# A change to a kernel

A Trainium2 kernel in raw Bass. Each change is traced through the code before it is run; then its result is given, and at the end why.

## The inputs

The reference program's inputs, by name, type and shape:

~~~text
x: float32 [16, 256, 256]
cond_512: float32 [16, 128]
L0_cond_k_aff_w: float32 [256, 128]
L0_cond_k_aff_b: float32 [256]
L0_cond_k_w: float32 [256, 256]
L0_cond_k_b: float32 [256]
L0_cond_o_aff_w: float32 [256, 128]
L0_cond_o_aff_b: float32 [256]
L0_cond_o_w: float32 [256, 256]
L0_cond_o_b: float32 [256]
L1_cond_weight: float32 [256, 256]
L1_cond_bias: float32 [256]
L1_cond_affine_w: float32 [256, 128]
L1_cond_affine_b: float32 [256]
L2_cond_down_project: float32 [256, 64]
L2_cond_down_gamma: float32 [128, 64]
L2_cond_down_beta: float32 [128, 64]
L2_cond_up_project: float32 [64, 256]
L2_cond_up_gamma: float32 [128, 256]
L2_cond_up_beta: float32 [128, 256]
L3_cond_W_dec: float32 [128, 7710]
L3_cond_b_dec: float32 [7710]
L3_cond_V: float32 [30, 256]
~~~

## The kernel

This version passes the check below. Parts that the changes do not touch are left out, as marked.

~~~python
from collections import namedtuple
from contextlib import ExitStack
import concourse.bass as bass
from concourse import mybir
ALU = mybir.AluOpType
ACT = mybir.ActivationFunctionType
AX_X = mybir.AxisListType.X
F32 = mybir.dt.float32
BF16 = mybir.dt.bfloat16
P = 128
LAYERS = 3
NEG = -1e30
EPS = 1e-8
# ... lines 14 to 16 left out
Step = namedtuple("Step", "i par uses")
def following(s):
    return Step(s.i + 1, 1 - s.par, s.uses + s.par)
# ... lines 20 to 27 left out
def cond_resid_kernel(nc, x, cond, ka_w, ka_b, k_w, k_b, oa_w, oa_b, o_w, o_b, w1, b1, la_w, la_b,
                      down, dgamma, dbeta, up, ugamma, ubeta, w_dec, b_dec, v_mat, out):
    B, N, F = x.shape
    S = cond.shape[1]
    H = 16
    D = F // H
    KC = F // P
    RANK = v_mat.shape[0]
    HID = down.shape[1]
    NB = 2
    T = NB * N
    STEPS = B // NB
    Q = T // P
# ... lines 41 to 43 left out
    GC = G // CH
    GAIN = 1.0 / float(S) ** 0.5
    PLACED = len(LEFT_PARTS) + len(RIGHT_PARTS)
    NDEC = w_dec.shape[1]
    UCH = 16
    assert (B, N, F, S, D, KC, XT * H) == (16, 256, 256, P, 16, 2, P) and NDEC == (F + 1) * RANK
    x_rows = x.rearrange("b n f -> (b n) f")
    out_rows = out.rearrange("b n f -> (b n) f")
    rows_dram = nc.dram_tensor("rows_dram", (B, 2 * HID + 2 * F), F32, kind="Internal").ap()
    u_dram = nc.dram_tensor("u_dram", (B, UCH * 512), F32, kind="Internal").ap()
    keys_dram = nc.dram_tensor("keys_dram", (2, 4, H, 2, D, G), F32, kind="Internal").ap()
    with ExitStack() as ctx:
        def sb(name, shape, dt=F32):
            return ctx.enter_context(nc.sbuf_tensor(name, shape, dt))
        def sem(name):
            return ctx.enter_context(nc.semaphore(name))
        ident = sb("ident", [P, P])
        cond_t = sb("cond_t", [P, 32])
        table_a = sb("table_a", [P, STEPS, 8])
        table_c = sb("table_c", [P, STEPS, 17])
        cur_a = sb("cur_a", [P, 8])
        cur_c = sb("cur_c", [P, 2, 17])
        w_t = sb("w_t", [P, LAYERS, KC, F])
        down_sb = sb("down_sb", [P, KC, HID])
        up_pad = sb("up_pad", [P, NB, F])
        v_pad = sb("v_pad", [P, NB, F])
        u_all = sb("u_all", [P, B, KC, RANK])
        biases = sb("biases", [P, 9, KC])
        eps_t = sb("eps_t", [P, 96])
        b_dec_t = sb("b_dec_t", [P, KC, RANK])
        ybias = sb("ybias", [P, STEPS])
        b_dec_c = sb("b_dec_c", [P, 1])
        mask = sb("mask", [P, 2, T], BF16)
        style = sb("style", [P, 6, B])
        style2 = sb("style2", [P, 6, B])
        x_in = sb("x_in", [P, 2, Q, F])
# ... lines 80 to 88 left out
        diag = sb("diag", [P, 2, GC, P])
# ... lines 90 to 101 left out
        w_mod = [sb(f"w_mod{n}", [P, NB, KC, F]) for n in range(LAYERS)]
# ... lines 103 to 109 left out
        raw_w = raw[:, 0:1536].rearrange("p (l k f) -> p l k f", l=LAYERS, k=KC)
        w_sq = raw[:, 1536:3072].rearrange("p (l k f) -> p l k f", l=LAYERS, k=KC)
        raw_a = raw[:, 3072:3840].rearrange("p (l k s) -> p l k s", l=LAYERS, k=KC)
        raw_c = raw[:, 3840:3968]
        aff_t = z[:, :, :, :].rearrange("p a g c -> p (a g c)")[:, 0:768].rearrange("p (l f) -> p l f", l=LAYERS)
        gb = x3[:, :, :].rearrange("p k t -> p (k t)")
        gamma_beta = gb[:, 0:640]
        row_sb = z_t[:, :, :, :].rearrange("p a g c -> p (a g c)")[:, 0:640]
        o_w_perm = y[:, :, :].rearrange("p k t -> p (k t)")[:, 0:512].rearrange("p (o c i) -> p o c i", o=KC, c=KC)
        w_dec_sb = gram[:, 1].rearrange("p a h t -> p (a h t)").bitcast(F32)[:, 0:NDEC]
        u_sb = o_rows[:, :, :, :].rearrange("p h x g -> p (h x g)").rearrange("p (k n) -> p k n", n=512)
        psum = ctx.enter_context(nc.psum_tensor("psum", [P, 8, 512], F32))
# ... lines 122 to 129 stand in the diff
        st_u = sem("st_u")
        ld_u = sem("ld_u")
# ... lines 132 to 138 left out
        ident_1 = sem("ident_1")
        pads_done = sem("pads_done")
        mask_base = sem("mask_base")
        mask_done = sem("mask_done")
        ld_mask = [sem(f"ld_mask{p}") for p in range(2)]
# ... lines 144 to 149 stand in the diff
        su_rows = sem("su_rows")
        su_rows_ev = sem("su_rows_ev")
        su_st = sem("su_st")
        su_dem = sem("su_dem")
        su_var = sem("su_var")
        su_sqrt = sem("su_sqrt")
        su_tab = sem("su_tab")
        su_u = sem("su_u")
        su_u_ev = sem("su_u_ev")
        su_o0 = sem("su_o0")
        su_uadd = sem("su_uadd")
        cur_a_set = sem("cur_a_set")
        wk_done = sem("wk_done")
# ... lines 163 to 199 left out
        y3_done = sem("y3_done")
        c6_mm = sem("c6_mm")
# ... lines 202 to 208 stand in the diff
            body(Step(0, 0, 0), "XSB")
            body(Step(1, 1, 0), "XKSBC")
            with eng.Fori(0, (STEPS - 4) // 2) as m:
                body(Step(2 * m + 2, 0, m + 1), "XKSBC")
                body(Step(2 * m + 3, 1, m + 1), "XKSBC")
            body(Step(STEPS - 2, 0, STEPS // 2 - 1), "KSBC")
            body(Step(STEPS - 1, 1, STEPS // 2 - 1), "BC")
            body(Step(STEPS, 0, STEPS // 2), "C")
        @block.sync
# ... lines 218 to 255 stand in the diff
                        sp.dma_start(dst, u_sb[32 * c:32 * c + B, :, :]).then_inc(st_u, 16)
                    else:
# ... lines 258 to 263 stand in the diff
                        src = u_dram[:, c * P * RANK:(c + 1) * P * RANK].rearrange("b (p k) -> p b k", k=RANK)
                        sp.dma_start(u_all[:, :, c, :], src).then_inc(ld_u, 16)
                    for b in range(NB):
                        src = u_dram.rearrange("(s b) n -> b n s", b=NB)[b][F * RANK:(F + 1) * RANK, :]
                        sp.dma_start(ybias[64 * b:64 * b + RANK, :], src).then_inc(ld_u, 16)
            def gates(s):
                used, first = held(sp, 2 * s.i, NB * s.i)
                rows = rows_dram[bass.ds(first, NB), :]
                wait(sp, gate_mul, used)
                sp.dma_start(down_row[:, :, :, :].rearrange("p b a h -> p b (a h)"),
                             rows[:, 0:2 * HID].unsqueeze(0).to_broadcast([P, NB, 2 * HID])).then_inc(ld_gate, 16)
                gamma, beta = rows[:, 2 * HID:2 * HID + F], rows[:, 2 * HID + F:2 * HID + 2 * F]
                sp.dma_start(up_row[:, :], gamma.unsqueeze(1).to_broadcast([NB, HID, F])).then_inc(ld_gate, 16)
                for b in range(NB):
                    sp.dma_start(beta_pad[HID * b:HID * (b + 1), b, :], beta[b:b + 1, :].to_broadcast([HID, F]))\
                        .then_inc(ld_gate, 16)
            def mask_rows(par):
                for side in range(2):
                    sp.dma_start(gram[96:98, par, side],
                                 mask[96:98, side, :].unsqueeze(1).to_broadcast([2, H, T]))\
                        .then_inc(ld_mask[par], 16)
# ... lines 285 to 294 stand in the diff
                    mask_rows(1)
                for c, done in (("h", h_done), ("m", m_done), ("l", l_done)):
                    sp.wait_ge(done, split)
                    for side, order in enumerate((LEFT_PARTS, RIGHT_PARTS)):
                        for g, o in enumerate(order):
# ... lines 300 to 305 stand in the diff
                    .then_inc(ld_keys[a.par], 16)
            def load_x(a):
                first, used = held(sp, a.i * T, 2 * (a.i - 1))
                rows = x_rows[bass.ds(first, T), :].rearrange("(q p) f -> p q f", p=P)
                wait(sp, xt_mm, used)
                sp.dma_start(x_in[:, a.par], rows).then_inc(ld_x[a.par], 16)
            def body(s, stages):
# ... lines 313 to 316 left out
                if "B" in stages:
                    sp.wait_ge(o_ev, CH * (s.i + 1))
                    for t in range(CH):
                        sp.dma_start(o_t[:, :, t].rearrange("p k x g -> p k (x g)"),
                                     o_rows[32 * t:32 * t + D].rearrange("p h x g -> p h (x g)")).then_inc(ld_o, 16)
                    gates(s)
                if "C" in stages:
                    c = preceding(s)
                    first, ready = held(sp, c.i * T, 2 * (c.i + 1))
# ... lines 326 to 337 stand in the diff
        @block.gpsimd
        def _(pool):
            pool.memset(ident[:, :], 0.0).then_inc(ident_0, 1)
            pool.wait_ge(ident_0, 1)
            pool.affine_select(out=ident[:, :], in_=ident[:, :], compare_op=ALU.not_equal, fill=1.0,
                               base=0, pattern=[[-1, P]], channel_multiplier=1).then_inc(ident_1, 1)
            pool.memset(cond_t[:, :], 0.0).then_inc(pads_done, 1)
            pool.memset(v_pad[:, :, :], 0.0).then_inc(pads_done, 1)
            pool.memset(b_dec_c[:, :], 0.0).then_inc(pads_done, 1)
            pool.memset(ybias[:, :], 0.0).then_inc(pads_done, 1)
            pool.memset(u_pad[:, :, :, :], 0.0).then_inc(pads_done, 1)
            pool.memset(beta_pad[:, :, :], 0.0).then_inc(pads_done, 1)
            pool.memset(up_pad[:, :, :], 0.0).then_inc(pads_done, 1)
            left, right = (mask[96:98, side, :].rearrange("p (t g) -> p t g", t=2) for side in range(2))
            pool.wait_ge(pads_done, 7)
            pool.memset(left, 1.0).then_inc(mask_base, 1)
            pool.memset(right, 0.0).then_inc(mask_base, 1)
            pool.wait_ge(mask_base, 2)
# ... lines 356 to 364 stand in the diff
                b = n % 2
                pool.tensor_tensor(z[:, b], z[:, b], row_inv[:, b, :].unsqueeze(2).to_broadcast([P, GC, 32]),
                                   ALU.mult).then_inc(norm_done, 1)
            def residue(a):
                pool.wait_ge(h_done, a.i + 1)
                wait(pool, l_done, a.i)
                pool.tensor_tensor(rest[:, :, :], keys[:, :, :], part["h"][:, :, :], ALU.subtract)\
                    .then_inc(r1_done, 1)
            def modulate(n, c, col, done):
                styles = cur_c[:, c.par, col:col + 4].rearrange("p (k b) -> p b k", b=NB)
                pool.tensor_tensor(w_mod[n][:, :, :, :], w_t[:, n].unsqueeze(1).to_broadcast([P, NB, KC, F]),
                                   styles.unsqueeze(3).to_broadcast([P, NB, KC, F]), ALU.mult).then_inc(done, 1)
            def modulate_low_rank(c):
# ... lines 378 to 386 left out
                for b in range(NB):
                    beta = down_row[:, b, 1, :].unsqueeze(1).to_broadcast([P, KC, HID])
                    mul = pool.tensor_tensor(w_down[:, b], w_down[:, b], beta, ALU.add)
                mul.then_inc(gate_mul, 1)
                pool.tensor_tensor(w_up_pad[:, :, :], w_up_pad[:, :, :], beta_pad[:, :, :], ALU.add)\
                    .then_inc(gate_mul, 1)
            def body(s, stages):
                c = preceding(s)
# ... lines 395 to 403 stand in the diff
                                       b_dec_t[:, :, :].rearrange("p c k -> p (c k)").unsqueeze(1)
                                       .to_broadcast([P, B, KC * RANK]).rearrange("p b (c k) -> p b c k", c=KC),
                                       ALU.add).then_inc(su_uadd, 1)
                if "C" in stages:
                    modulate_low_rank(c)
# ... lines 409 to 438 stand in the diff
                wait(act, res_done, 2 * a.i)
# ... lines 440 to 446 stand in the diff
                    act.wait_ge(r1_done, a.i)
                    act.wait_ge(h_done, a.i)
                act.wait_ge(cur_a_set, a.i + 1)
                for c in range(KC):
                    act.wait_ge(k_mm, 2 * a.i + c + 1)
                    for b in range(NB):
                        t = slice(N * b, N * (b + 1))
                        act.activation(keys[:, c, t], pa[:, c, t], ACT.Identity, bias=biases[:, 3, c:c + 1],
                                       scale=cur_a[:, 4 + 2 * c + b:5 + 2 * c + b]).then_inc(keys_ev, 1)
            def exponent(s, n):
                act.wait_ge(z_done, CH * s.i + n + 1)
                b = n % 2
                act.activation(z[:, b], z[:, b], ACT.Exp, scale=D ** -0.5).then_inc(exp_done, 1)
            def spread_diagonal(s, n):
                act.wait_ge(zt_done, CH * s.i + n + 1)
                wait(act, av_mm, CH * s.i + n - 1)
                if isinstance(s.i, int) and s.i == 0 and n == 0:
                    act.wait_ge(diag_zero, 1)
                b = n % 2
                for q in range(4):
                    r = slice(32 * q, 32 * q + 32)
                    act.activation(diag[r, b, :, r], z_t[r, b], ACT.Copy).then_inc(diag_done, 1)
            def body(s, stages):
# ... lines 470 to 481 stand in the diff
                    for o in range(KC):
                        act.wait_ge(c2_mm, 2 * c.i + o + 1)
                        for b in range(NB):
                            t = slice(N * b, N * (b + 1))
                            k = 12 + 2 * o + b
                            act.activation(y[:, o, t], pc[:, o, t], ACT.Identity, bias=biases[:, 5, o:o + 1],
# ... lines 488 to 501 left out
                if "X" in stages:
                    x_evacuate(following(following(s)))
                if "C" in stages:
                    wait(act, st_out, 16 * c.i)
                    for o in range(2):
                        act.wait_ge(c7_mm, 2 * c.i + o + 1)
                        act.activation(out_sb[:, 2 * o:2 * o + 2, :].rearrange("p q f -> p (q f)"), pc[:, o, :],
# ... lines 509 to 557 stand in the diff
                dve.wait_ge(cur_a_set, a.i + 1)
                wait(dve, k_mm, 2 * a.i)
                for b in range(NB):
                    for c in range(KC):
                        dve.tensor_scalar(w_mod[0][:, b, c, :], w_t[:, 0, c, :],
                                          cur_a[:, 2 * c + b:2 * c + b + 1], None, ALU.mult).then_inc(wk_done, 1)
# ... lines 564 to 568 left out
            def split_high(a):
                dve.wait_ge(keys_ev, 4 * (a.i + 1))
                if not (isinstance(a.i, int) and a.i == 0):
                    before = preceding(a)
                    dve.wait_ge(ld_gram[before.par], 16 * PLACED * (before.uses + 1))
                dve.tensor_copy(part["h"][:, :, :], keys[:, :, :]).then_inc(h_done, 1)
            def split_low(a):
                dve.wait_ge(r1_done, a.i + 1)
                dve.tensor_copy(part["m"][:, :, :], rest[:, :, :]).then_inc(m_done, 1)
                dve.wait_ge(m_done, a.i + 1)
                dve.tensor_tensor(part["l"][:, :, :], rest[:, :, :], part["m"][:, :, :], ALU.subtract)\
                    .then_inc(l_done, 1)
# ... lines 581 to 590 left out
            def row_sums(s, n):
                k = CH * s.i + n
                b = n % 2
                dve.wait_ge(exp_done, k + 1)
                dve.tensor_reduce(row_sum[:, b, :], z[:, b], AX_X, ALU.add).then_inc(sum_done, 1)
                dve.wait_ge(sum_done, k + 1)
                wait(dve, norm_done, k - 1)
                dve.reciprocal(row_inv[:, b, :], row_sum[:, b, :]).then_inc(inv_done, 1)
            def transpose(s, n):
                k = CH * s.i + n
                b = n % 2
                dve.wait_ge(norm_done, k + 1)
                wait(dve, diag_done, 4 * (k - 1))
                dve.transpose(z_t[:, b].rearrange("p g j -> p (g j)"), z[:, b].rearrange("p g j -> p (g j)"))\
                    .then_inc(zt_done, 1)
            def o_evacuate(s, n):
# ... lines 607 to 612 left out
                src = psum[:, OB + n % 2, :].rearrange("p (r q h) -> p r q h", r=4, q=4)
                dst = o_rows[:, :, :, n * 4:n * 4 + 4].rearrange("p h (t q) r -> p r q (h t)", t=2)
                dve.tensor_copy(dst, src).then_inc(o_ev, 1)
            def add_l0(c, o):
                dve.wait_ge(c1_mm, 2 * c.i + o + 1)
                for b in range(NB):
                    t = slice(N * b, N * (b + 1))
                    k = 4 + 2 * o + b
                    last = dve.scalar_tensor_tensor(x1[:, o, t], pc[:, o, t], cur_c[:, c.par, k:k + 1],
                                                    x_res[:, c.par, o, t], ALU.mult, ALU.add)
                last.then_inc(x1_done, 1)
            def clip(c, o):
                dve.wait_ge(c2_ev, 4 * c.i + 2 * o + 2)
                dve.tensor_scalar(y[:, o, :], y[:, o, :], -CLAMP, CLAMP, ALU.max, ALU.min).then_inc(clip_done, 1)
# ... lines 627 to 644 stand in the diff
                    row_sums(s, 3)
                if "K" in stages:
# ... lines 647 to 655 stand in the diff
                    clip(c, 1)
                    for o in range(KC):
                        dve.wait_ge(clip_done, 2 * c.i + o + 1)
                        dve.tensor_tensor(x2[:, o, :], y[:, o, :], x1[:, o, :], ALU.add).then_inc(x2_done, 1)
# ... lines 660 to 668 stand in the diff
                    dve.tensor_copy(cur_c[:, s.par], table_c[:, s.i, :]).then_inc(cur_c_set, 1)
                    o_evacuate(s, 2)
                if "C" in stages:
                    wait(dve, c7_mm, 2 * c.i)
                    for o in range(KC):
                        dve.wait_ge(c4_mm, 2 * c.i + o + 1)
                        dve.scalar_tensor_tensor(x3[:, o, :], x2[:, o, :], 2.0, pc[:, o, :], ALU.mult, ALU.add)\
# ... lines 676 to 685 left out
                if "C" in stages:
                    for o in range(KC):
                        dve.wait_ge(c6_mm, 2 * c.i + o + 1)
                        dve.tensor_tensor(x3[:, o, :], pc[:, o, :], x3[:, o, :], ALU.add).then_inc(x4_done, 1)
                if "S" in stages:
# ... lines 691 to 710 stand in the diff
            keep_x(following(first))
            split_high(following(first))
            split_low(following(first))
            steps(dve, body)
# ... lines 715 to 755 stand in the diff
                for c in range(KC):
                    for q in range(Q):
                        last = nc.tensor.transpose(pa[:, c, q * P:(q + 1) * P],
                                                   x_in[:, a.par, q, c * P:(c + 1) * P], ident[:, :])
                    last.then_inc(xt_mm, 1)
            def project_keys(a):
                pe.wait_ge(xt_ev, a.i + 1)
                pe.wait_ge(wk_done, 4 * (a.i + 1))
                for o in range(KC):
                    for b in range(NB):
                        for c in range(KC):
# ... lines 767 to 786 stand in the diff
                    grp = (g // 4) * GC + n * 4 + g % 4
                    for q in range(4):
                        last = mm(psum[32 * q:32 * q + 32, SC + n % 2, 32 * g:32 * g + 32],
                                  left[:, :, q * G + grp], right[:, :, q * G + grp],
                                  start=True, stop=True)
                last.then_inc(g_mm, 1)
            def values(s, n):
                if n == 0:
                    pe.wait_ge(ld_keys[s.par], 16 * (s.uses + 1))
                    if isinstance(s.i, int) and s.i == 0:
                        pe.wait_ge(su_o0, 1)
# ... lines 798 to 800 left out
                for r in range(4):
                    for c in range(4):
                        last = mm(psum[32 * c:32 * c + D, OB + n % 2, P * r:P * (r + 1)],
# ... lines 804 to 817 left out
            def layer1(c):
                pe.wait_ge(x1_done, 2 * (c.i + 1))
                pe.wait_ge(w1_done, c.i + 1)
                for o in range(KC):
                    for b in range(NB):
                        for k in range(KC):
                            last = mm(pc[:, o, N * b:N * (b + 1)], w_mod[2][:, b, k, o * P:(o + 1) * P],
                                      x1[:, k, N * b:N * (b + 1)], start=(k == 0), stop=(k == KC - 1))
                    last.then_inc(c2_mm, 1)
            def low_rank_in(w, src, done):
                for k in range(KC):
                    for b in range(NB):
                        last = mm(pc[64 * b:64 * b + 64, 0, 0:N], w[:, b, k, :], src[:, k, N * b:N * (b + 1)],
                                  start=(k == 0), stop=(k == KC - 1))
                last.then_inc(done, 1)
            def low_rank_out(w, src, done):
                for o in range(KC):
                    for b in range(NB):
                        last = mm(pc[:, o, N * b:N * (b + 1)], w[:, b, o * P:(o + 1) * P], src[:, :],
                                  start=True, stop=True)
                    last.then_inc(done, 1)
# ... lines 839 to 851 stand in the diff
                    values(s, 0)
                    values(s, 1)
# ... lines 854 to 877 left out
                if rest:
                    pe.wait_ge(x4_done, 2 * (c.i + 1))
                    for o in range(2):
                        for q in range(2 * o, 2 * o + 2):
                            for k in range(KC):
                                at = (q % 2) * F + k * P
                                last = nc.tensor.transpose(pc[:, o, at:at + P], x3[:, k, q * P:(q + 1) * P],
                                                           ident[:, :])
                        last.then_inc(c7_mm, 1)
# ... lines 887 to 897 stand in the diff
_INS = ['x', 'cond_512', 'L0_cond_k_aff_w', 'L0_cond_k_aff_b', 'L0_cond_k_w', 'L0_cond_k_b', 'L0_cond_o_aff_w',
        'L0_cond_o_aff_b', 'L0_cond_o_w', 'L0_cond_o_b', 'L1_cond_weight', 'L1_cond_bias', 'L1_cond_affine_w',
# ... lines 900 to 913 left out
    for i, (shape, dtype) in enumerate(_OUTS):
# ... lines 915 to 920 left out
~~~

## The check

Each version is built for the chip and then run in the instruction-level simulator with its race detector on. The run must end, and the outputs must be finite and agree with the reference within bounds. A version can fail by a data race, a semaphore race, a deadlock, NaN or inf, wrong values, a read of memory that it has not written, or a refusal by the build. The simulator fills memory that was never written with NaN and refuses most reads of bytes that still belong to an earlier tile. The race detector takes semaphore waits and drains, with what follows from them, as order. Queue order serves between TensorE's matmuls and transposes, except in the row-tile case below; on another engine it does not order a compute instruction's write after an earlier compute instruction's read, whatever the distance. It also counts as data races, when nothing orders them, two engines on one PSUM bank and 32-partition quadrant, reads included; two matmuls from different row tiles of one tiling mode into one bank and quadrant; and two Pool instructions in which different Q7 cores both read or both write the same 16 partitions, the cores being counted from each operand's start partition. A wait on an engine's compute instruction covers its earlier compute instructions. Most reads of SBUF or PSUM bytes last written under another tensor's name are refused, padding included.

## Change 1, to the kernel above

~~~diff
--- before.py
+++ after.py
@@ -122,8 +122,12 @@
         SC, OB, PA, PC = 0, 2, 4, 6
         pa = psum[:, PA:PA + 2, :]
         pc = psum[:, PC:PC + 2, :]
+        ld_k = sem("ld_k")
         ld_w = sem("ld_w")
-        ld_dec = sem("ld_dec")
+        ld_g = sem("ld_g")
+        ld_wdec = sem("ld_wdec")
+        ld_pads = sem("ld_pads")
+        ld_bias_k = sem("ld_bias_k")
         ld_bias = sem("ld_bias")
         ld_x = [sem(f"ld_x{p}") for p in range(2)]
         st_rows = sem("st_rows")
@@ -144,6 +148,7 @@
         diag_zero = sem("diag_zero")
         su_perm = sem("su_perm")
         su_t = sem("su_t")
+        su_aff = sem("su_aff")
         su_ev = sem("su_ev")
         su_sq = sem("su_sq")
         su_style = sem("su_style")
@@ -202,7 +207,13 @@
         x4_done = sem("x4_done")
         c7_mm = sem("c7_mm")
         out_ev = sem("out_ev")
+        W_BANK = (2, 3, 6)
+        DEM = (slice(0, 2 * B), slice(2 * B, 6 * B))
         block = ctx.enter_context(nc.Block())
+        def bias_column(v, c, permuted):
+            if permuted:
+                return v.rearrange("(a c d) -> c d a", a=H // 2, c=KC)[c]
+            return v.rearrange("(c p) -> c p", c=KC)[c]
         def perm(ap):
             return ap.rearrange("p (a c d) -> p c d a", a=H // 2, c=KC)
         def steps(eng, body):
@@ -218,38 +229,25 @@
         def _(sp):
             def load(dst, src, s):
                 sp.dma_start(dst, src).then_inc(s, 16)
+            load(raw_c[0:B, :], cond, ld_k)
+            load(raw_a[:, 0], ka_w.rearrange("(k p) s -> p k s", p=P), ld_k)
+            for c in range(KC):
+                load(raw_w[:, 0, c], k_w.rearrange("(a c d) i -> c d a i", a=H // 2, c=KC)[c], ld_k)
+            load(x_in[:, 0], x_rows[0:T, :].rearrange("(q p) f -> p q f", p=P), ld_x[0])
             with nc.allow_non_contiguous_dma(reason="bias columns"):
-                load(raw_c[0:B, :], cond, ld_w)
-                for n, w in enumerate((ka_w, oa_w, la_w)):
-                    load(raw_a[:, n], w.rearrange("(k p) s -> p k s", p=P), ld_w)
-                for c in range(KC):
-                    load(raw_w[:, 0, c], k_w.rearrange("(a c d) i -> c d a i", a=H // 2, c=KC)[c], ld_w)
-                for n, w in ((1, o_w), (2, w1)):
-                    load(raw_w[:, n], w.rearrange("(k p) i -> p k i", p=P), ld_w)
-                load(x_in[:, 0], x_rows[0:T, :].rearrange("(q p) f -> p q f", p=P), ld_x[0])
-                for n, (v, permuted) in enumerate(((ka_b, False), (oa_b, True), (la_b, False),
-                                                   (k_b, True), (o_b, False), (b1, False))):
+                for n, v, permuted in ((0, ka_b, False), (3, k_b, True)):
                     for c in range(KC):
-                        if permuted:
-                            src = v.rearrange("(a c d) -> c d a", a=H // 2, c=KC)[c]
-                        else:
-                            src = v.rearrange("(c p) -> c p", c=KC)[c]
-                        load(biases[:, n, c:c + 1], src, ld_bias)
-                load(down_sb[:, :, :], down.rearrange("(k p) h -> p k h", p=P), ld_w)
-                for n, (w, o) in enumerate(((dgamma, 0), (dbeta, HID), (ugamma, 2 * HID), (ubeta, 2 * HID + F))):
-                    load(gamma_beta[:, o:o + w.shape[1]], w, ld_w)
-                load(w_dec_sb, w_dec, ld_dec)
-                for c in range(KC):
-                    load(b_dec_t[:, c, :], b_dec[c * P * RANK:(c + 1) * P * RANK].rearrange("(p k) -> p k", k=RANK), ld_dec)
-                sp.wait_ge(pads_done, 7)
-                for b in range(NB):
-                    load(up_pad[HID * b:HID * (b + 1), b, :], up, ld_dec)
-                    load(v_pad[64 * b:64 * b + RANK, b, :], v_mat, ld_dec)
-                    load(b_dec_c[64 * b:64 * b + RANK, :], b_dec[F * RANK:(F + 1) * RANK].rearrange("(k o) -> k o", o=1), ld_dec)
-                sp.wait_ge(su_rows_ev, 2)
-                sp.dma_start(rows_dram, row_sb[0:B, :]).then_inc(st_rows, 16)
+                        load(biases[:, n, c:c + 1], bias_column(v, c, permuted), ld_bias_k)
+            for n, w in ((1, oa_w), (2, la_w)):
+                load(raw_a[:, n], w.rearrange("(k p) s -> p k s", p=P), ld_w)
+            for n, w in ((1, o_w), (2, w1)):
+                load(raw_w[:, n], w.rearrange("(k p) i -> p k i", p=P), ld_w)
+            load(w_dec_sb, w_dec, ld_wdec)
+            for w, o in ((dgamma, 0), (dbeta, HID), (ugamma, 2 * HID), (ubeta, 2 * HID + F)):
+                load(gamma_beta[:, o:o + w.shape[1]], w, ld_g)
+            load(down_sb[:, :, :], down.rearrange("(k p) h -> p k h", p=P), ld_g)
             def decoder_out():
-                sp.wait_ge(su_u_ev, 3)
+                sp.wait_ge(su_u_ev, 4)
                 for c in range(4):
                     dst = u_dram.rearrange("b (k c n) -> c b k n", c=4, n=512)[c]
                     if c < 3:
@@ -258,6 +256,7 @@
                         sp.dma_start(dst[:, 0:3, :], u_sb[96:96 + B, 0:3, :]).then_inc(st_u, 16)
                         last = NDEC - (UCH - 1) * 512
                         sp.dma_start(dst[:, 3, 0:last], u_sb[96:96 + B, 3, 0:last]).then_inc(st_u, 16)
+            def decoder_in():
                 sp.wait_ge(st_u, 16 * 5)
                 with nc.allow_non_contiguous_dma(reason="bias columns"):
                     for c in range(KC):
@@ -285,10 +284,12 @@
             def spread(a):
                 evacuated, read, split, stored = held(sp, 4 * (a.i + 1), CH * (a.i - 1), a.i + 1, 64 * (a.uses + 1))
                 sp.wait_ge(keys_ev, evacuated)
-                for q in range(4):
+                def store_keys(q):
                     sp.dma_start(keys_dram[a.par, q].rearrange("j t d g -> d (j t) g"),
                                  keys[:, :, :].rearrange("p b (t q g) -> p (b t) q g", t=2, q=4)[:, :, q, :])\
                         .then_inc(st_keys[a.par], 16)
+                store_keys(0)
+                store_keys(1)
                 wait(sp, g_mm, read)
                 if isinstance(a.i, int) and a.i == 1:
                     sp.wait_ge(su_u, UCH)
@@ -300,6 +301,9 @@
                             if o == c:
                                 sp.dma_start(gram[16 * g:16 * g + 16, a.par, side, :, :], part[c][:, :, :])\
                                     .then_inc(ld_gram[a.par], 16)
+                    if c == "m":
+                        store_keys(2)
+                        store_keys(3)
                 sp.wait_ge(st_keys[a.par], stored)
                 wait(sp, av_mm, read)
                 sp.dma_start(keys_v[:, a.par, :, :], keys_dram[a.par].rearrange("q j t d g -> (q j t) d g"))\
@@ -326,12 +330,15 @@
                     rows = out_rows[bass.ds(first, T), :].rearrange("(q p) f -> p q f", p=P)
                     sp.wait_ge(out_ev, ready)
                     sp.dma_start(rows, out_sb[:, :, :]).then_inc(st_out, 16)
+            load_x(Step(1, 1, 0))
             sp.wait_ge(mask_done, 2)
             mask_rows(0)
-            load_x(Step(1, 1, 0))
             spread(Step(0, 0, 0))
+            sp.wait_ge(su_rows_ev, 2)
+            sp.dma_start(rows_dram, row_sb[0:B, :]).then_inc(st_rows, 16)
             decoder_out()
             spread(Step(1, 1, 0))
+            decoder_in()
             sp.wait_ge(st_rows, 16)
             steps(sp, body)
             sp.wait_ge(st_out, 16 * STEPS)
@@ -356,9 +363,20 @@
             for ap, fill in ((left, 0.0), (right, NEG)):
                 pool.affine_select(out=ap, in_=ap, compare_op=ALU.is_equal, fill=fill, base=0,
                                    pattern=[[-1, 2], [0, N]], channel_multiplier=1).then_inc(mask_done, 1)
-            pool.wait_ge(mask_done, 2)
-            pool.wait_ge(su_dem, 1)
-            pool.memset(diag[:, :, :, :], 0.0).then_inc(diag_zero, 1)
+            with nc.allow_non_contiguous_dma(reason="bias columns"):
+                for n, v, permuted in ((4, o_b, False), (1, oa_b, True), (2, la_b, False), (5, b1, False)):
+                    for c in range(KC):
+                        pool.dma_start(biases[:, n, c:c + 1], bias_column(v, c, permuted)).then_inc(ld_bias, 16)
+                pool.wait_ge(pads_done, 7)
+                for b in range(NB):
+                    pool.dma_start(up_pad[HID * b:HID * (b + 1), b, :], up).then_inc(ld_pads, 16)
+                    pool.dma_start(v_pad[64 * b:64 * b + RANK, b, :], v_mat).then_inc(ld_pads, 16)
+                    pool.dma_start(b_dec_c[64 * b:64 * b + RANK, :],
+                                   b_dec[F * RANK:(F + 1) * RANK].rearrange("(k o) -> k o", o=1))\
+                        .then_inc(ld_pads, 16)
+                for c in range(KC):
+                    pool.dma_start(b_dec_t[:, c, :], b_dec[c * P * RANK:(c + 1) * P * RANK]
+                                   .rearrange("(p k) -> p k", k=RANK)).then_inc(ld_pads, 16)
             def normalise(s, n):
                 pool.wait_ge(inv_done, CH * s.i + n + 1)
                 pool.wait_ge(exp_done, CH * s.i + n + 1)
@@ -395,9 +413,11 @@
                 if "B" in stages:
                     normalise(s, 0)
                     normalise(s, 1)
+                if "K" in stages:
+                    residue(following(s))
                 if isinstance(s.i, int) and s.i == 0:
                     pool.wait_ge(ld_u, 64)
-                    pool.wait_ge(ld_dec, 16 * 9)
+                    pool.wait_ge(ld_pads, 16 * 8)
                     pool.tensor_tensor(table_c[:, :, 16], ybias[:, :], b_dec_c[:, :].to_broadcast([P, STEPS]),
                                        ALU.add).then_inc(su_uadd, 1)
                     pool.tensor_tensor(u_all[:, :, :, :], u_all[:, :, :, :],
@@ -409,30 +429,29 @@
                 if "B" in stages:
                     normalise(s, 2)
                     normalise(s, 3)
-                if "K" in stages:
-                    residue(following(s))
                 if "B" in stages:
                     pool.wait_ge(cur_c_set, s.i + 1)
                     wait(pool, c1_mm, 2 * s.i)
                     modulate(1, s, 0, wo_done)
                     wait(pool, c2_mm, 2 * s.i)
                     modulate(2, s, 8, w1_done)
+            pool.wait_ge(mask_done, 2)
             residue(Step(0, 0, 0))
+            pool.wait_ge(su_dem, 2)
+            pool.memset(diag[:, :, :, :], 0.0).then_inc(diag_zero, 1)
             residue(Step(1, 1, 0))
             steps(pool, body)
         @block.scalar
         def _(act):
-            for n in range(LAYERS):
-                act.wait_ge(su_t, 3 + n)
-                act.activation(w_t[:, n].rearrange("p k f -> p (k f)"), psum[:, 2 + n, :], ACT.Copy)\
-                    .then_inc(su_ev, 1)
-                act.activation(w_sq[:, n].rearrange("p k f -> p (k f)"), psum[:, 2 + n, :], ACT.Square)\
-                    .then_inc(su_sq, 1)
-            act.wait_ge(su_rows, 1)
-            act.activation(row_sb[0:32, 0:2 * HID], psum[0:32, 7, 0:2 * HID], ACT.Copy).then_inc(su_rows_ev, 1)
-            act.activation(row_sb[0:32, 2 * HID:640], psum[0:32, 6, :], ACT.Copy).then_inc(su_rows_ev, 1)
-            act.wait_ge(su_var, 1)
-            act.activation(eps_t[:, :], eps_t[:, :], ACT.Sqrt).then_inc(su_sqrt, 1)
+            def weights(n):
+                act.wait_ge(su_t, (2, 4, 5)[n])
+                src = psum[:, W_BANK[n], :]
+                act.activation(w_t[:, n].rearrange("p k f -> p (k f)"), src, ACT.Copy).then_inc(su_ev, 1)
+                act.activation(w_sq[:, n].rearrange("p k f -> p (k f)"), src, ACT.Square).then_inc(su_sq, 1)
+            def square_roots(n):
+                act.wait_ge(su_var, n + 1)
+                t = DEM[n]
+                act.activation(eps_t[:, t], eps_t[:, t], ACT.Sqrt).then_inc(su_sqrt, 1)
             def x_evacuate(a):
                 act.wait_ge(xt_mm, 2 * (a.i + 1))
                 wait(act, k_mm, 2 * a.i)
@@ -440,7 +459,7 @@
                 act.activation(x_t[:, :, :], pa, ACT.Copy).then_inc(xt_ev, 1)
             def keys_evacuate(a):
                 if isinstance(a.i, int) and a.i == 0:
-                    act.wait_ge(ld_bias, 16 * 12)
+                    act.wait_ge(ld_bias_k, 16 * 4)
                 else:
                     before = preceding(a)
                     act.wait_ge(st_keys[before.par], 64 * (before.uses + 1))
@@ -470,12 +489,13 @@
                 c = preceding(s)
                 if "B" in stages:
                     exponent(s, 1)
+                if "K" in stages:
+                    keys_evacuate(following(s))
+                if "B" in stages:
                     spread_diagonal(s, 0)
                     spread_diagonal(s, 1)
                     exponent(s, 2)
                     exponent(s, 3)
-                if "K" in stages:
-                    keys_evacuate(following(s))
                 if "C" in stages:
                     act.wait_ge(cur_c_set, c.i + 1)
                     wait(act, x2_done, 2 * c.i)
@@ -509,49 +529,43 @@
                                        ACT.Copy).then_inc(out_ev, 1)
                 if "S" in stages:
                     exponent(following(s), 0)
+            weights(0)
             x_evacuate(Step(0, 0, 0))
+            square_roots(0)
             keys_evacuate(Step(0, 0, 0))
             x_evacuate(Step(1, 1, 0))
+            weights(1)
+            weights(2)
+            act.wait_ge(su_rows, 1)
+            act.activation(row_sb[0:32, 0:2 * HID], psum[0:32, 0, 0:2 * HID], ACT.Copy).then_inc(su_rows_ev, 1)
+            act.activation(row_sb[0:32, 2 * HID:640], psum[0:32, 1, :], ACT.Copy).then_inc(su_rows_ev, 1)
+            square_roots(1)
             keys_evacuate(Step(1, 1, 0))
             exponent(Step(0, 0, 0), 0)
             steps(act, body)
         @block.vector
         def _(dve):
-            dve.wait_ge(ld_w, 16 * 13)
-            for o in range(KC):
-                dve.tensor_copy(o_w_perm[:, o].rearrange("p c (d a) -> p c d a", d=D), perm(raw_w[:, 1, o, :]))\
-                    .then_inc(su_perm, 1)
-            dve.wait_ge(su_t, 2)
-            dve.wait_ge(pads_done, 7)
-            flat = psum[:, 0:2, :].rearrange("p k n -> p (k n)")
-            dve.tensor_copy(aff_t[:, 0, :], flat[:, 0:F]).then_inc(su_ev, 1)
-            dve.tensor_copy(aff_t[:, 1, :].rearrange("p (c d a) -> p c d a", c=KC, d=D), perm(flat[:, F:2 * F]))\
-                .then_inc(su_ev, 1)
-            dve.tensor_scalar(aff_t[:, 2, :], flat[:, 2 * F:3 * F], GAIN, None, ALU.mult).then_inc(su_ev, 1)
-            dve.tensor_copy(cond_t[:, 0:B], flat[:, 3 * F:3 * F + B]).then_inc(su_ev, 1)
-            dve.wait_ge(su_style, 1)
-            dve.wait_ge(ld_bias, 16 * 12)
-            dve.tensor_tensor(style[:, :, :], psum[:, 5, 0:96].rearrange("p (k b) -> p k b", b=B),
-                              biases[:, 0:3, :].rearrange("p l c -> p (l c)").unsqueeze(2).to_broadcast([P, 6, B]),
-                              ALU.add).then_inc(su_st, 1)
-            dve.wait_ge(su_st, 1)
-            dve.tensor_tensor(style2[:, :, :], style[:, :, :], style[:, :, :], ALU.mult).then_inc(su_st, 1)
             def by_step(ap):
                 return ap.rearrange("p c (s b) -> p c s b", b=NB)
             def columns(table, at):
                 return table[:, :, at:at + 4].rearrange("p s (c b) -> p c s b", b=NB)
-            dve.tensor_copy(columns(table_a, 0), by_step(style[:, 0:2, :])).then_inc(su_tab, 1)
-            dve.tensor_copy(columns(table_c, 0), by_step(style[:, 2:4, :])).then_inc(su_tab, 1)
-            dve.tensor_copy(columns(table_c, 8), by_step(style[:, 4:6, :])).then_inc(su_tab, 1)
-            dve.wait_ge(su_dem, 1)
-            dve.tensor_scalar(eps_t[:, :], psum[:, 0, 0:96], EPS, None, ALU.add).then_inc(su_var, 1)
-            dve.wait_ge(su_sqrt, 1)
-            dem = style2[:, :, :].rearrange("p k b -> p (k b)")
-            dve.reciprocal(dem, eps_t[:, :]).then_inc(su_st, 1)
-            dve.wait_ge(su_st, 3)
-            dve.tensor_copy(columns(table_a, 4), by_step(style2[:, 0:2, :])).then_inc(su_tab, 1)
-            dve.tensor_copy(columns(table_c, 4), by_step(style2[:, 2:4, :])).then_inc(su_tab, 1)
-            dve.tensor_copy(columns(table_c, 12), by_step(style2[:, 4:6, :])).then_inc(su_tab, 1)
+            def styles(n, layers):
+                k = slice(2 * layers.start, 2 * layers.stop)
+                dve.wait_ge(su_style, n + 1)
+                cols = psum[:, 7, k.start * B:k.stop * B].rearrange("p (k b) -> p k b", b=B)
+                dve.tensor_tensor(style[:, k, :], cols, biases[:, layers, :].rearrange("p l c -> p (l c)")
+                                  .unsqueeze(2).to_broadcast([P, k.stop - k.start, B]), ALU.add).then_inc(su_st, 1)
+                dve.wait_ge(su_st, 3 * n + 1)
+                dve.tensor_tensor(style2[:, k, :], style[:, k, :], style[:, k, :], ALU.mult).then_inc(su_st, 1)
+            def demodulations(n):
+                t = DEM[n]
+                dve.wait_ge(su_dem, n + 1)
+                dve.tensor_scalar(eps_t[:, t], psum[:, 7, 96 + t.start:96 + t.stop], EPS, None, ALU.add)\
+                    .then_inc(su_var, 1)
+                dve.wait_ge(su_sqrt, n + 1)
+                dem = style2[:, :, :].rearrange("p k b -> p (k b)")
+                dve.reciprocal(dem[:, t], eps_t[:, t]).then_inc(su_st, 1)
+                dve.wait_ge(su_st, 3 * n + 3)
             def prepare_a(a):
                 wait(dve, keys_ev, 4 * a.i)
                 dve.tensor_copy(cur_a[:, :], table_a[:, a.i, :]).then_inc(cur_a_set, 1)
@@ -627,18 +641,23 @@
             def body(s, stages):
                 c = preceding(s)
                 a = following(s)
+                if "B" in stages:
+                    transpose(s, 0)
+                    row_sums(s, 1)
+                if "K" in stages:
+                    split_high(a)
                 if "C" in stages:
                     dve.wait_ge(cur_c_set, c.i + 1)
                     dve.wait_ge(res_done, 2 * (c.i + 1))
                     wait(dve, x2_done, 2 * c.i)
                     add_l0(c, 0)
                 if "B" in stages:
-                    transpose(s, 0)
-                    row_sums(s, 1)
+                    transpose(s, 1)
                 if "C" in stages:
                     add_l0(c, 1)
-                if "B" in stages:
-                    transpose(s, 1)
+                if "K" in stages:
+                    split_low(a)
+                if "B" in stages:
                     shift(s, 2)
                     shift(s, 3)
                     row_sums(s, 2)
@@ -647,9 +666,6 @@
                     keep_x(a)
                 if "B" in stages:
                     transpose(s, 2)
-                if "K" in stages:
-                    split_high(a)
-                if "B" in stages:
                     transpose(s, 3)
                 if "C" in stages:
                     clip(c, 0)
@@ -660,9 +676,6 @@
                 if "B" in stages:
                     o_evacuate(s, 0)
                     o_evacuate(s, 1)
-                if "K" in stages:
-                    split_low(a)
-                if "B" in stages:
                     if isinstance(s.i, int) and s.i == 0:
                         dve.wait_ge(su_uadd, 1)
                     wait(dve, y3_done, s.i - 1)
@@ -691,20 +704,54 @@
                     shift(a, 0)
                     row_sums(a, 0)
                     shift(a, 1)
-            dve.wait_ge(su_tab, 6)
+            dve.wait_ge(su_t, 1)
+            dve.wait_ge(pads_done, 7)
+            dve.tensor_copy(aff_t[:, 0, :], psum[:, 0, 0:F]).then_inc(su_aff, 1)
+            dve.tensor_copy(cond_t[:, 0:B], psum[:, 1, F:F + B]).then_inc(su_aff, 1)
+            dve.wait_ge(ld_bias_k, 16 * 4)
+            styles(0, slice(0, 1))
+            dve.tensor_copy(columns(table_a, 0), by_step(style[:, 0:2, :])).then_inc(su_tab, 1)
+            dve.wait_ge(su_ev, 1)
+            dve.wait_ge(su_tab, 1)
+            for b in range(NB):
+                for c in range(KC):
+                    dve.tensor_scalar(w_mod[0][:, b, c, :], w_t[:, 0, c, :],
+                                      table_a[:, 0, 2 * c + b:2 * c + b + 1], None, ALU.mult).then_inc(wk_done, 1)
+            demodulations(0)
+            dve.tensor_copy(columns(table_a, 4), by_step(style2[:, 0:2, :])).then_inc(su_tab, 1)
+            dve.wait_ge(su_tab, 2)
+            dve.tensor_copy(cur_a[:, :], table_a[:, 0, :]).then_inc(cur_a_set, 1)
+            dve.wait_ge(ld_w, 16 * 4)
+            for o in range(KC):
+                dve.tensor_copy(o_w_perm[:, o].rearrange("p c (d a) -> p c d a", d=D), perm(raw_w[:, 1, o, :]))\
+                    .then_inc(su_perm, 1)
             first = Step(0, 0, 0)
-            prepare_a(first)
+            dve.wait_ge(ld_bias, 16 * 8)
             keep_x(first)
             split_high(first)
+            dve.wait_ge(su_t, 3)
+            dve.tensor_copy(aff_t[:, 1, :].rearrange("p (c d a) -> p c d a", c=KC, d=D), perm(psum[:, 0, F:2 * F]))\
+                .then_inc(su_aff, 1)
+            dve.tensor_scalar(aff_t[:, 2, :], psum[:, 1, 0:F], GAIN, None, ALU.mult).then_inc(su_aff, 1)
             split_low(first)
             prepare_a(following(first))
+            styles(1, slice(1, 3))
+            dve.tensor_copy(columns(table_c, 0), by_step(style[:, 2:4, :])).then_inc(su_tab, 1)
+            dve.tensor_copy(columns(table_c, 8), by_step(style[:, 4:6, :])).then_inc(su_tab, 1)
+            demodulations(1)
+            dve.tensor_copy(columns(table_c, 4), by_step(style2[:, 2:4, :])).then_inc(su_tab, 1)
+            dve.tensor_copy(columns(table_c, 12), by_step(style2[:, 4:6, :])).then_inc(su_tab, 1)
+            dve.wait_ge(su_ev, 2)
+            dve.wait_ge(su_sq, 2)
+            dve.memset(psum[:, OB:OB + 2, :], 0.0).then_inc(su_o0, 1)
+            dve.wait_ge(su_u, UCH // 2)
+            dve.tensor_copy(u_sb[:, 0:2, :], psum[:, 6:8, :]).then_inc(su_u_ev, 1)
             dve.wait_ge(su_u, UCH)
-            dve.tensor_copy(u_sb[:, 0:3, :], psum[:, 0:3, :]).then_inc(su_u_ev, 1)
-            dve.tensor_copy(u_sb[0:96, 3, :], psum[0:96, 3, :]).then_inc(su_u_ev, 1)
+            dve.tensor_copy(u_sb[:, 2, :], psum[:, 6, :]).then_inc(su_u_ev, 1)
+            dve.tensor_copy(u_sb[0:96, 3, :], psum[0:96, 7, :]).then_inc(su_u_ev, 1)
             last = NDEC - (UCH - 1) * 512
-            dve.tensor_copy(u_sb[96:128, 3, 0:last], psum[96:128, 3, 0:last]).then_inc(su_u_ev, 1)
-            dve.wait_ge(su_u_ev, 3)
-            dve.memset(psum[:, OB:OB + 2, :], 0.0).then_inc(su_o0, 1)
+            dve.tensor_copy(u_sb[96:128, 3, 0:last], psum[96:128, 7, 0:last]).then_inc(su_u_ev, 1)
+            dve.wait_ge(st_rows, 16)
             shift(first, 0)
             row_sums(first, 0)
             shift(first, 1)
@@ -715,41 +762,35 @@
         @block.tensor
         def _(pe):
             mm = nc.tensor.matmul
-            pe.wait_ge(ident_1, 1)
-            pe.wait_ge(ld_w, 16 * 13)
-            slot = psum[:, 0:5, :].rearrange("p k (s n) -> p (k s) n", n=P)
-            for n in range(LAYERS):
+            def affine_transposes(n):
                 for c in range(KC):
-                    last = nc.tensor.transpose(slot[:, 2 * n + c, :], raw_a[:, n, c, :], ident[:, :])
-                    if 2 * n + c == 3:
-                        last.then_inc(su_t, 1)
-            nc.tensor.transpose(slot[:, 6, 0:B], raw_c[0:B, :], ident[0:B, 0:B]).then_inc(su_t, 1)
-            pe.wait_ge(su_perm, 2)
-            for n in range(LAYERS):
+                    k = 2 * n + c
+                    last = nc.tensor.transpose(psum[:, k // 4, (k % 4) * P:(k % 4 + 1) * P], raw_a[:, n, c, :],
+                                               ident[:, :])
+                return last
+            def weight_transposes(n):
                 for c in range(KC):
                     for o in range(KC):
                         src = raw_w[:, n, o, :]
                         src = o_w_perm[:, o, c, :] if n == 1 else src[:, c * P:(c + 1) * P]
-                        last = nc.tensor.transpose(slot[:, 8 + 4 * n + 2 * c + o, :], src, ident[:, :])
+                        k = 2 * c + o
+                        last = nc.tensor.transpose(psum[:, W_BANK[n], k * P:(k + 1) * P], src, ident[:, :])
                 last.then_inc(su_t, 1)
-            pe.wait_ge(su_ev, 7)
-            for n in range(LAYERS):
-                for c in range(KC):
-                    src = aff_t[:, n, c * P:(c + 1) * P]
-                    k = (2 * n + c) * B
-                    last = mm(psum[:, 5, k:k + B], src, cond_t[:, 0:B], start=True, stop=True)
-            last.then_inc(su_style, 1)
-            mm(psum[0:32, 7, 0:2 * HID], cond_t[:, :], gamma_beta[:, 0:2 * HID], start=True, stop=True)
-            mm(psum[0:32, 6, :], cond_t[:, :], gamma_beta[:, 2 * HID:640], start=True, stop=True).then_inc(su_rows, 1)
-            pe.wait_ge(su_st, 2)
-            pe.wait_ge(su_sq, LAYERS)
-            for n in range(LAYERS):
-                for o in range(KC):
-                    k = (2 * n + o) * B
+            def style_products(layers):
+                for n in layers:
                     for c in range(KC):
-                        last = mm(psum[:, 0, k:k + B], w_sq[:, n, c, o * P:(o + 1) * P], style2[:, 2 * n + c, :],
-                                  start=(c == 0), stop=(c == KC - 1))
-            last.then_inc(su_dem, 1)
+                        k = (2 * n + c) * B
+                        last = mm(psum[:, 7, k:k + B], aff_t[:, n, c * P:(c + 1) * P], cond_t[:, 0:B],
+                                  start=True, stop=True)
+                last.then_inc(su_style, 1)
+            def square_sums(layers):
+                for n in layers:
+                    for o in range(KC):
+                        k = 96 + (2 * n + o) * B
+                        for c in range(KC):
+                            last = mm(psum[:, 7, k:k + B], w_sq[:, n, c, o * P:(o + 1) * P], style2[:, 2 * n + c, :],
+                                      start=(c == 0), stop=(c == KC - 1))
+                last.then_inc(su_dem, 1)
             def x_transposes(a):
                 pe.wait_ge(ld_x[a.par], 16 * (a.uses + 1))
                 wait(pe, keys_ev, 4 * a.i)
@@ -767,20 +808,17 @@
                             last = mm(pa[:, o, N * b:N * (b + 1)], w_mod[0][:, b, c, o * P:(o + 1) * P],
                                       x_t[:, c, N * b:N * (b + 1)], start=(c == 0), stop=(c == KC - 1))
                     last.then_inc(k_mm, 1)
-            def decoder():
-                pe.wait_ge(ld_dec, 16 * 9)
-                pe.wait_ge(su_var, 1)
-                for k in range(UCH):
+            def decoder(half):
+                for k in range(UCH // 2 * half, UCH // 2 * (half + 1)):
                     q = k % 4
                     w = min(512, NDEC - 512 * k)
-                    mm(psum[32 * q:32 * q + 32, k // 4, 0:w], cond_t[:, :], w_dec_sb[:, 512 * k:512 * k + w],
+                    mm(psum[32 * q:32 * q + 32, 6 + k // 4 % 2, 0:w], cond_t[:, :], w_dec_sb[:, 512 * k:512 * k + w],
                        start=True, stop=True).then_inc(su_u, 1)
             def scores(s, n):
                 if n == 0:
                     pe.wait_ge(ld_gram[s.par], 16 * PLACED * (s.uses + 1))
                 if isinstance(s.i, int) and s.i == 0 and n == 0:
                     pe.wait_ge(ld_mask[0], 32)
-                    pe.wait_ge(su_u_ev, 3)
                 wait(pe, z_done, CH * s.i + n - 1)
                 left, right = (gram[0:98, s.par, side].rearrange("p h (t m) -> p (h t) m", t=2) for side in range(2))
                 for g in range(GC):
@@ -839,13 +877,13 @@
             def body(s, stages):
                 c, a = preceding(s), following(s)
                 attention, rest = "B" in stages, "C" in stages
+                if "K" in stages:
+                    project_keys(a)
                 if rest:
                     project_o(c)
                 if attention:
                     scores(s, 2)
                     scores(s, 3)
-                if "K" in stages:
-                    project_keys(a)
                 if rest:
                     layer1(c)
                 if attention:
@@ -887,11 +925,40 @@
                 if "S" in stages:
                     scores(a, 1)
             first = Step(0, 0, 0)
+            pe.wait_ge(ident_1, 1)
+            pe.wait_ge(ld_k, 16 * 4)
+            affine_transposes(0)
+            nc.tensor.transpose(psum[:, 1, F:F + B], raw_c[0:B, :], ident[0:B, 0:B]).then_inc(su_t, 1)
+            weight_transposes(0)
             x_transposes(first)
+            pe.wait_ge(su_aff, 2)
+            style_products((0,))
+            pe.wait_ge(su_st, 2)
+            pe.wait_ge(su_sq, 1)
+            square_sums((0,))
             project_keys(first)
             x_transposes(following(first))
-            decoder()
+            pe.wait_ge(ld_w, 16 * 4)
+            affine_transposes(1)
+            affine_transposes(2).then_inc(su_t, 1)
+            pe.wait_ge(su_perm, 2)
+            weight_transposes(1)
+            weight_transposes(2)
+            pe.wait_ge(su_aff, 4)
+            style_products((1, 2))
+            pe.wait_ge(ld_g, 16 * 5)
+            mm(psum[0:32, 0, 0:2 * HID], cond_t[:, :], gamma_beta[:, 0:2 * HID], start=True, stop=True)
+            mm(psum[0:32, 1, :], cond_t[:, :], gamma_beta[:, 2 * HID:640], start=True, stop=True).then_inc(su_rows, 1)
+            pe.wait_ge(su_st, 5)
+            pe.wait_ge(su_sq, LAYERS)
+            square_sums((1, 2))
+            pe.wait_ge(ld_wdec, 16)
+            pe.wait_ge(su_rows_ev, 2)
+            pe.wait_ge(su_var, 2)
+            decoder(0)
             project_keys(following(first))
+            pe.wait_ge(su_u_ev, 1)
+            decoder(1)
             scores(first, 0)
             scores(first, 1)
             steps(pe, body)
~~~

### Trace

1. Hunks in order.
- New semaphores `ld_k`, `ld_g`, `ld_wdec`, `ld_pads`, `ld_bias_k`, `su_aff`; `ld_dec` goes. `W_BANK = (2, 3, 6)`, `DEM`, `bias_column`.
- SP: loads split over the new semaphores; `decoder_in` split off; `store_keys(2)`, `(3)` move behind "m"; the `rows_dram` store moves behind `spread(0)`.
- Pool: issues the bias and pad DMAs; `residue` moves earlier in `body`; the `diag` memset moves behind `residue(0)`.
- ACT: `weights`, `square_roots`; rows now in banks 0, 1; `keys_evacuate` earlier.
- DVE: setup split by layer; `split_high`, `split_low` earlier; the OB memset earlier; `u_sb` copied from banks 6, 7.
- PE: styles and square sums in bank 7; `decoder(half)` in banks 6, 7; `project_keys` first in `body`.

2. Counts. `ld_k` 1+1+2=4; `ld_bias_k` 4; `ld_w` 4; `ld_g` 5; `ld_wdec` 1; `ld_bias` 8; `ld_pads` 6+2=8. Each wait takes the full total. `su_t` is raised by PE alone: 1 cond, 2 weights 0, 3 affines, 4, 5 weights 1, 2, matching `(2, 4, 5)`. `su_st` 1 to 6 matches `3n+1`, `3n+3`, PE's 2 and 5. `su_u_ev` totals 4. `su_ev`, `su_aff`, `su_u` each have one engine.

3. Operands. The Pool DMAs touch DRAM and SBUF only, fp32. The `b_dec_t`, `b_dec_c` and bias loads stay inside `allow_non_contiguous_dma`; those moved out have a contiguous last dim. Each matmul output lies in one bank; bank 7 columns of the styles and square sums reach 96+96=192.

4. Banks 0, 1. PE writes bank 0 columns 0:256 and bank 1 columns 256:272; DVE reads after `su_t>=1`. `affine_transposes(1)`, `(2)` follow `pe.wait_ge(su_aff, 2)`. DVE reads them after `su_t>=3`; the row matmuls follow `su_aff>=4`. ACT reads after `su_rows`; `scores(first, 0)` follows `pe.wait_ge(su_rows_ev, 2)`. That last wait replaces the removed `su_u_ev>=3`.

5. Bank 7. Styles 0 are read before `su_st` 2, which gates `square_sums((0,))`. Can `style_products((1, 2))` meet the read in `demodulations(0)`? `su_aff>=4` is a later DVE instruction and covers it. `su_st>=5` gates the second sums, `su_var>=2` gates `decoder(0)`. Groups run k by k, so a `start=True` clears no open group.

6. Bank 6. `weight_transposes(2)` writes it; ACT reads in `weights(2)`; `su_rows_ev>=2` comes later on ACT, so `decoder(0)` is ordered. Half 0: k 0-3 bank 6, k 4-7 bank 7, giving `u_sb[:, 0:2]`. Half 1 waits `su_u_ev>=1`; k 8-11 bank 6, 12-15 bank 7. Is the first `pc` write ordered after the last copies? It falls in `body(1)`, after `scores` of step 1 waited `z_done`, raised by DVE after those copies if `shift` raises it; that code is left out.

7. Banks 2, 3. ACT reads bank 2 in `weights(0)`, bank 3 in `weights(1)`. The memset follows `su_ev>=2` and `su_sq>=2`; `values` waits `su_o0`. Ordered.

8. Aliases.
- `aff_t` and `row_sb` were last read by PE (`su_style`) and the store; `dve.wait_ge(st_rows, 16)` stands before `shift(first, 0)`, and `transpose(0, 0)` into `z_t` follows it.
- `pool.wait_ge(su_dem, 2)` precedes the `diag` memset and covers PE's reads of `raw_w`, `raw_a`, `w_sq`; `su_perm` covers DVE's. Whether `raw` views `diag` is left out.
- `w_dec_sb` is `gram[:, 1]`; `spread(1)` waits `su_u>=16` before `mask_rows(1)` and the parts.
- `u_sb` is `o_rows`. `o_evacuate(0, 0)` follows `su_uadd>=1` only for n=2 in the printed body, as before; earlier, `values(0, 0)` needs `diag_done` and `ld_keys[0]`. Step 11 returns to this.
- `eps_t`, `style2` are read only in slices already written.

9. `style2` overwritten by `reciprocal`: `su_dem>=n+1` covers PE's read. `style2[:, 2:6]` is disjoint from DEM[0] columns 0:32. The inline `w_mod[0]` writes raise `wk_done` to 4, `cur_a_set` to 1, as `prepare_a(first)` did. `prepare_a(1)` reads `table_a` after `su_tab>=2`. `table_c`: the old `su_tab>=6` is gone; its copies are read by `cur_c` in `body(0)`. DVE later waits on its own `m_done` (2) and `sum_done`, which cover the earlier copies.

10. Prologue cycles. PE `su_perm` needs DVE past `su_sqrt` 1, available. `split_high(0)` needs `keys_ev` 4; `su_t` 3 comes from PE without DVE beyond `su_perm`. `split_low(0)` needs `residue(0)`, which needs `h_done` 1. SP `spread(0)` ends, then waits `su_rows_ev`; ACT reaches it after `x_evacuate(1)`, weights 4, 5 and `su_rows`, the latter needing `su_aff` 4. `prepare_a(1)` waits `k_mm` 2. `project_keys(1)` needs `wk_done` 8, given before `styles(1)`. `shift(first, 0)` needs scores, hence `decoder(1)`, `ld_gram[0]`, `ld_mask[0]`. `keys_evacuate(1)` needs `st_keys[0]` 64, issued after `m_done` 1. `decoder_out` needs four copies. All resolve.

11. `o_rows` against the `st_u` stores. `o_evacuate(0, 0)` writes `o_rows`; the stores of `decoder_out` read it. In DVE's `body(0)` the printed order is `o_evacuate(s, 0)`, `(s, 1)`, then `su_uadd>=1`. `body(0)` is "XSB", without K, so it runs no `split_high` and no `ld_gram` wait. The passing version has the same order, with `decoder_out` waiting `st_u` 80 on SP. What carried the order to DVE? Pool: in `body(0)` it waits `ld_u>=64` between `normalise(s, 1)` and `normalise(s, 2)`. DVE's `transpose(s, 2)` waits `norm_done` 3 before `o_evacuate(s, 0)`. The `ld_u` loads are issued after `sp.wait_ge(st_u, 16 * 5)` in `decoder_in`. The chain still holds. No cycle arises: `spread(1)` needs `l_done` 2, given in DVE's prologue, with `g_mm`, `av_mm` targets 0.

12. Steady body, s=1, a=2. PE `project_keys(2)` needs `xt_ev` 3 (X of `body(0)`) and `wk_done` 12. Where `prepare_a` is called is left out; if it lay late in the same body, DVE's early `split_high(a)` would wait on it, so this rests on lines 676 to 685. ACT: `keys_evacuate(2)` waits `st_keys[1]` 64, `r1_done` 2, `h_done` 2, all from the prologue. DVE: `transpose(s, 0)`, `row_sums(s, 1)`, `split_high(2)` needs `keys_ev` 12, `ld_gram[1]`. Pool: `normalise` 0, 1, then `residue(2)`; `split_low(2)` follows `transpose(s, 1)`. `spread_diagonal` comes after the keys and blocks none of these. SP's `spread(2)` waits `g_mm` 4 and `av_mm` 4, from step 0. Last K trip, s=6, a=7: `keys_ev` 32, `st_keys[0]` 64·4, `ld_gram[0]` 16·PLACED·4, same pattern.

13. `keys` reuse. All four stores still raise `st_keys` to 64 per use, and ACT waits that total before rewriting. `part["m"]`, `part["l"]` are rewritten after `split_high`'s `ld_gram` wait. `rest` is guarded by `l_done>=a.i`. `x_t` rewriting waits `k_mm`.

14. Pool-loaded data. `biases[:, 4]`, 1, 2 reach DVE after `ld_bias>=128`; `biases[:, 5]` reaches ACT through `c2_mm`, `x1_done`. `v_pad`, `up_pad`, `b_dec_t` follow `ld_pads>=128` on Pool, reaching PE through `su_uadd`, `wo_done`. `down_sb` reaches Pool through `su_dem` 2, after PE's `ld_g` wait.

15. Weighing. No printed line shows a race, miscount or cycle. Open points lie in unprinted code, the place of `prepare_a` and the owner of `raw` among them. The riskiest new access is the reuse of banks 6 and 7 by `decoder`, closed by `pe.wait_ge(su_rows_ev, 2)`, `pe.wait_ge(su_var, 2)` and `pe.wait_ge(su_u_ev, 1)`. The version is expected to pass.

Verdict before the run: it passes the check (chance of passing: 62 in 100).

### Result

The version passed the check.

## Why change 1 passed

A near version failed with a data race:

~~~text
PsumBankConflict: PSUM bank conflict (core 0): DVE READ(psum) and the earlier PE WRITE(psum) both use PSUM bank 7, partitions 0-31, and nothing orders them: the earlier instruction is PE instruction #54 and engine DVE is only synchronized with PE instructions through #53.
Prior Instruction I-2062 :  PE Matmult wait:S[ld_g]>=80 out=[dt.float32@psum_set+3776:[[4096, 32], [1, 128]]] in=[dt.float32@x3_set:[[1024, 128], [1, 128]], dt.float32@cond_t_set:[[32, 128], [1, 32]]] start_tensor_calc=True stop_tensor_calc=True tile_size=(128, 32) tile_position=(0, 0) 
[cut]
~~~

From that version to this one:

~~~diff
--- before.py
+++ after.py
@@ -538,5 +538,5 @@
             weights(2)
             act.wait_ge(su_rows, 1)
-            act.activation(row_sb[0:32, 0:2 * HID], psum[0:32, 7, 192:192 + 2 * HID], ACT.Copy).then_inc(su_rows_ev, 1)
+            act.activation(row_sb[0:32, 0:2 * HID], psum[0:32, 0, 0:2 * HID], ACT.Copy).then_inc(su_rows_ev, 1)
             act.activation(row_sb[0:32, 2 * HID:640], psum[0:32, 1, :], ACT.Copy).then_inc(su_rows_ev, 1)
             square_roots(1)
@@ -948,5 +948,5 @@
             style_products((1, 2))
             pe.wait_ge(ld_g, 16 * 5)
-            mm(psum[0:32, 7, 192:192 + 2 * HID], cond_t[:, :], gamma_beta[:, 0:2 * HID], start=True, stop=True)
+            mm(psum[0:32, 0, 0:2 * HID], cond_t[:, :], gamma_beta[:, 0:2 * HID], start=True, stop=True)
             mm(psum[0:32, 1, :], cond_t[:, :], gamma_beta[:, 2 * HID:640], start=True, stop=True).then_inc(su_rows, 1)
             pe.wait_ge(su_st, 5)
~~~

The tightest place is PSUM bank 7, shared in turn by `style_products`, `square_sums` and `decoder`. After `style_products((1, 2))` raises `su_style` to 2, DVE's `styles(1, slice(1, 3))` reads `psum[:, 7, 32:96]` on all partitions, while PE runs on to the two row matmuls with only `pe.wait_ge(ld_g, 16 * 5)` in front. The deciding rule is the check's: two engines on one bank and 32-partition quadrant need an order, whatever the columns. The Trainium skill, "PSUM — Partial Sum Buffer", states the same for the chip.

In the near version the first row matmul wrote `psum[0:32, 7, 192:192 + 2 * HID]`. The message's I-2062 fits it: `wait:S[ld_g]>=80`, offset 3776 = 7·512 + 192, 32 partitions, 128 columns. DVE was ordered only through PE #53, likely the last style matmul, so the unnamed DVE read is likely the `tensor_tensor` in `styles`. The columns were disjoint, the bank and quadrant were not.

Here that matmul writes `psum[0:32, 0, 0:2 * HID]`. `pe.wait_ge(su_aff, 4)` covers DVE's last reads of banks 0 and 1, ACT reads after `su_rows`, and `pe.wait_ge(su_rows_ev, 2)` precedes the scores. PE's next write to bank 7 follows `pe.wait_ge(su_st, 5)`. The original kernel also had this matmul in bank 7, but its styles lay in bank 5.

The trace in hindsight. Steps 4 and 5 decided it: row matmuls in banks 0 and 1 behind `su_aff>=4`, bank 7 rewritten behind `su_st>=5` and `su_var>=2`. Step 15 ranked `decoder` riskiest; the near version broke at the row matmul.

Step 8 holds on `aff_t` and `row_sb`, though it leaves the chain unsaid. The store behind `st_rows` waits for `su_rows_ev`, ACT's copies wait for `su_rows`, and PE raises `su_rows` after the style matmuls that read `aff_t`. So `dve.wait_ge(st_rows, 16)` guards `z` as well as `z_t`; the `su_style` wait in `styles(1, slice(1, 3))` already covered `z`.

Steps 6 (`shift` raising `z_done`), 8 (owner of `raw`) and 12 (place of `prepare_a`, `spread(2)` call) rested on left-out lines. The pass settles these for the simulator only; the chip was not run.

To carry over. When setup results are repacked into shared PSUM banks, list for each matmul the bank and quadrant it writes and check that no other engine may be reading that bank and quadrant then; disjoint columns do not separate them.
